# A change to a kernel

A Trainium2 kernel in raw Bass. Each change is traced through the code before it is run; then its result is given, and at the end why.

## The inputs

From the reference program:

~~~python
kernel_name = 'mk_conv_preact_d1_conv_nhwc256_868303'
_drawn_inputs = setup_inputs
def setup_inputs(seed: int = 0):
    np.random.seed(seed)
    _w = jnp.asarray
    def _rec_inputs():
        import jax
        import jax.numpy as jnp
        _gk = jax.random.key(seed)
        x = 7.22e-05 + 1 * jax.random.normal(jax.random.fold_in(_gk, 1), (32, 32, 32, 256), jnp.float32)
        return x
    x = _rec_inputs()
    def _L0_conv_setup():
        import jax, jax.numpy as jnp
        import numpy as np
        C = 256
        key = jax.random.key(seed)
        ks = jax.random.split(key, 9)
        B, H, W = (32, 32, 32)
        s = C ** (-0.5)
        inputs = jax.random.normal(ks[0], (B, H, W, C), jnp.float32)
        Wq = jax.random.normal(ks[1], (C, C), jnp.float32) * s
        Wk = jax.random.normal(ks[2], (C, C), jnp.float32) * s
        Wv = jax.random.normal(ks[3], (C, C), jnp.float32) * s
        Wo = jax.random.normal(ks[4], (C, C), jnp.float32) * s
        bq = jnp.zeros((C,), jnp.float32)
        bk = jnp.zeros((C,), jnp.float32)
        bv = jnp.zeros((C,), jnp.float32)
        bo = jnp.zeros((C,), jnp.float32)
        return {'inputs': inputs, 'Wq': Wq, 'bq': bq, 'Wk': Wk, 'bk': bk, 'Wv': Wv, 'bv': bv, 'Wo': Wo, 'bo': bo}
    _L0_conv_all = _L0_conv_setup()
    _L0_conv_in = {k: v for k, v in _L0_conv_all.items() if k in ('Wq', 'bq', 'Wk', 'bk', 'Wv', 'bv', 'Wo', 'bo', )}
    del _L0_conv_all
    return {
        "x": x,
        "L0_conv_Wq": _L0_conv_in["Wq"],
        "L0_conv_bq": _L0_conv_in["bq"],
        "L0_conv_Wk": _L0_conv_in["Wk"],
        "L0_conv_bk": _L0_conv_in["bk"],
        "L0_conv_Wv": _L0_conv_in["Wv"],
        "L0_conv_bv": _L0_conv_in["bv"],
        "L0_conv_Wo": _L0_conv_in["Wo"],
        "L0_conv_bo": _L0_conv_in["bo"],
    }
def setup_inputs(seed=0):
    import zlib
    import numpy as np
    out = dict(_drawn_inputs(seed))
    spreads = {'L0_conv_bq': (0.0, 0.8),
     'L0_conv_bk': (0.0, 0.8),
     'L0_conv_bv': (0.0, 0.1),
     'L0_conv_bo': (0.0, 0.1)}
    factors = {}
    for name, (base, spread) in spreads.items():
        noise = np.random.default_rng([zlib.crc32(name.encode()), seed]).standard_normal(out[name].shape)
        drawn = base * np.exp(spread * noise) if base else spread * noise
        out[name] = jnp.asarray(drawn.astype(out[name].dtype))
    for name, factor in factors.items():
        out[name] = (out[name] * factor).astype(out[name].dtype)
    return out
~~~

## The kernel

This version passes the check below.

~~~python
from contextlib import ExitStack
import concourse.bass as bass
from concourse import mybir
F32 = mybir.dt.float32
F32R = mybir.dt.float32r
ALU = mybir.AluOpType
ACT = mybir.ActivationFunctionType
AX_X = mybir.AxisListType.X
P = 128
GROUPS = 32
EPS = 1e-5
def attention_kernel(nc, x, x_turned, wq, bq, wk, bk, wv, bv, wo, bo, out):
    B, H, W, C = x.shape
    N = H * W
    T = N // P
    K = C // P
    CH = 2
    Q = N // CH
    TQ = Q // P
    GC = C // GROUPS
    PIECE = 2
    NP = T // PIECE
    SQ = 32
    NQ = P // SQ
    NG = SQ // GC
    QB = Q // SQ
    SB = 4
    VC = C + 2
    VROW = 272
    SCALE = float(C) ** -0.5
    x_v = x.rearrange("b h w c -> b (h w) c").rearrange("b (p t) c -> b p t c", t=T)
    out_v = out.rearrange("b h w c -> b (h w) c").rearrange("b (p t) c -> b p t c", t=T)
    with ExitStack() as ctx:
        def sb(name, shape, dt=F32):
            return ctx.enter_context(nc.sbuf_tensor(name, shape, dt))
        def sem(name):
            return ctx.enter_context(nc.semaphore(name))
        def banks(name, n):
            return [ctx.enter_context(nc.psum_tensor(f"{name}{i}", [P, 512], F32)) for i in range(n)]
        ps_s = banks("ps_s", SB)
        ps_o = banks("ps_o", TQ)
        ps_g = [ps_o[0], ps_o[1], ps_s[2], ps_s[3]]
        ps_turn = [ps_o[0], ps_o[1], ps_s[2]]
        ps_a, ps_vo, ps_gb, ps_ob, ps_idle = ps_s[0], ps_s[1], ps_s[3], ps_o[3], ps_o[2]
        ident = sb("ident", [P, P])
        ones = sb("ones", [P, P])
        a_hi = sb("a_hi", [P, K, C], F32R)
        a_lo = sb("a_lo", [P, K, C], F32R)
        x_t = sb("x_t", [P, K, N])
        h_hi = sb("h_hi", [P, K, N], F32R)
        h_lo = sb("h_lo", [P, K, N], F32R)
        g_hi = sb("g_hi", [P, K, N], F32R)
        g_lo = sb("g_lo", [P, K, N], F32R)
        v_lo = sb("v_lo", [P, T, C], F32R)
        sb("shift", [P, 8])
        p_hi = [sb(f"p_hi{c}", [P, T, Q], F32R) for c in range(CH)]
        p_lo = [sb(f"p_lo{c}", [P, T, Q], F32R) for c in range(CH)]
        vo_hi = sb("vo_hi", [P, K, C], F32R)
        vo_lo = sb("vo_lo", [P, K, C], F32R)
        v_rows = sb("v_rows", [P, T, VROW], F32R)
        v_hi = v_rows[:, :, 6:6 + VC]
        v_hi_chan = v_hi[:, :, VC - C:VC]
        minus_half = sb("minus_half", [P, NG])
        g_bias = sb("g_bias", [P, K])
        out_bias = sb("out_bias", [P, C])
        bn_parts = sb("bn_parts", [P, K, 2, 6])
        chan = sb("chan", [P, 2, SQ])
        chan_turned = sb("chan_turned", [P, 2, SQ])
        mean_sum = sb("mean_sum", [P, NG])
        dev = sb("dev", [P, NG, GC])
        dev2 = sb("dev2", [P, NG, GC])
        spread = sb("spread", [P, NG, GC])
        var_sum = sb("var_sum", [P, NG])
        g_var = sb("g_var", [P, NG])
        group_stats = sb("group_stats", [P, 2, NG])
        norm = sb("norm", [P, 2, SQ])
        s_buf = [sb(f"s_buf{c}", [P, T, Q]) for c in range(CH)]
        top2 = sb("top2", [P, 2, Q])
        top_turned = sb("top_turned", [P, Q])
        part_max = sb("part_max", [P, QB])
        parts = sb("parts", [SQ, NQ, QB])
        query_max = sb("query_max", [P, QB])
        row_max = sb("row_max", [P, Q])
        rden = sb("rden", [P, T])
        x_last = sb("x_last", [P, TQ, C])
        o_buf = [sb(f"o_buf{c}", [P, TQ, C]) for c in range(CH)]
        raw = s_buf[1][:, 0:4, :].rearrange("p w (k n) -> p w k n", k=K)
        turned = s_buf[1][:, 4:7, :].rearrange("p w (k n) -> p w k n", k=K)
        wo_sb = raw[:, 3, :, :]
        tail = s_buf[1][:, 7, :]
        bias_cols = tail[:, 0:2 * K]
        bq_col, bv_col = tail[:, 0:K], tail[:, K:2 * K]
        bo_row = tail[0:1, 8:8 + C]
        bias_rows = tail[0:2 * K, 8 + C:8 + C + P]
        weighed = o_buf[1][:, 0, :]
        wq_in = sem("wq_in")
        wk_in = sem("wk_in")
        bias_in = sem("bias_in")
        bias_turned_ps = sem("bias_turned_ps")
        bias_turned = sem("bias_turned")
        x_last_in = sem("x_last_in")
        x_last_done = sem("x_last_done")
        last_stored = sem("last_stored")
        wv_in = sem("wv_in")
        wo_in = sem("wo_in")
        const_step = sem("const_step")
        w_turned_ps = sem("w_turned_ps")
        w_turned = sem("w_turned")
        bias_sum = sem("bias_sum")
        fold_ps = sem("fold_ps")
        fold_hi = sem("fold_hi")
        g_bias_done = sem("g_bias_done")
        out_bias_done = sem("out_bias_done")
        fold_done = sem("fold_done")
        x_copied = [sem(f"x_copied{c}") for c in range(CH)]
        xt_landed = [sem(f"xt_landed{k}") for k in range(K)]
        bn_done = sem("bn_done")
        chan_done = sem("chan_done")
        chan_turned_done = sem("chan_turned_done")
        mean_step = sem("mean_step")
        spread_step = sem("spread_step")
        var_done = sem("var_done")
        rstd_done = sem("rstd_done")
        norm_done = sem("norm_done")
        first_h = sem("first_h")
        first_h_hi = sem("first_h_hi")
        first_h_lo = sem("first_h_lo")
        h_done = sem("h_done")
        h_hi_done = sem("h_hi_done")
        h_lo_done = sem("h_lo_done")
        g_ps = sem("g_ps")
        g_hi_done = sem("g_hi_done")
        g_lo_done = sem("g_lo_done")
        v_ps = sem("v_ps")
        v_hi_done = sem("v_hi_done")
        v_lo_done = sem("v_lo_done")
        s_ps = sem("s_ps")
        s_out = sem("s_out")
        top_step = sem("top_step")
        top_turned_done = sem("top_turned_done")
        part_max_done = sem("part_max_done")
        parts_gathered = sem("parts_gathered")
        query_max_done = sem("query_max_done")
        row_max_done = sem("row_max_done")
        diff_done = sem("diff_done")
        p_hi_done = sem("p_hi_done")
        p_done = sem("p_done")
        p_lo_done = sem("p_lo_done")
        o_ps = sem("o_ps")
        rden_done = sem("rden_done")
        o_out = sem("o_out")
        stored = [sem(f"stored{c}") for c in range(CH)]
        block = ctx.enter_context(nc.Block())
        def after(eng, semaphore, value):
            if not isinstance(value, int) or value > 0:
                eng.wait_ge(semaphore, value)
        def nothing(*_):
            pass
        FIRST_V = (2, 3, 0, 1)
        @block.sync
        def _(sp):
            def load_turned(b):
                after(sp, h_lo_done, b * 2)
                for k in range(K):
                    sp.dma_start(x_t[:, k, :], x_turned[b, k * P:(k + 1) * P, :]).then_inc(xt_landed[k], 16)
            def residual(b, c):
                after(sp, x_copied[c], b * 16)
                sp.dma_start(out_v[b, :, c * TQ:(c + 1) * TQ, :],
                             x_v[b, :, c * TQ:(c + 1) * TQ, :]).then_inc(x_copied[c], 16)
            def load_pairs(n, w, landed):
                sp.dma_start(raw[:, n, :, :], w.rearrange("(p k) n -> p k n", k=K)).then_inc(landed, 16)
            load_turned(0)
            load_pairs(0, wq, wq_in)
            load_pairs(1, wk, wk_in)
            load_pairs(2, wv, wv_in)
            sp.dma_start(raw[:, 3, :, :], wo.rearrange("(k p) n -> p k n", p=P)).then_inc(wo_in, 16)
            sp.dma_start(bias_rows[0:K, :], bq.rearrange("(k p) -> k p", p=P)).then_inc(bias_in, 16)
            sp.dma_start(bias_rows[K:2 * K, :], bv.rearrange("(k p) -> k p", p=P)).then_inc(bias_in, 16)
            sp.dma_start(bo_row, bo.rearrange("(a n) -> a n", a=1)).then_inc(bias_in, 16)
            load_turned(1)
            residual(0, 0)
            residual(0, 1)
            residual(1, 0)
            residual(1, 1)
            def body(b):
                load_turned(b + 1)
                residual(b + 1, 0)
                residual(b + 1, 1)
            def store_last_tiles():
                for j in range(TQ):
                    sp.wait_ge(o_out, B * 8 - TQ + (j + 1))
                    sp.dma_start(out_v[B - 1, :, TQ + j:TQ + j + 1, :],
                                 o_buf[1][:, j:j + 1, :]).then_inc(last_stored, 16)
            with sp.Fori(1, B - 2) as b:
                body(b)
            load_turned(B - 1)
            residual(B - 1, 0)
            sp.dma_start(x_last[:], x_v[B - 1, :, TQ:2 * TQ, :]).then_inc(x_last_in, 16)
            store_last_tiles()
            after(sp, x_copied[0], 16 * B)
            after(sp, x_copied[1], 16 * (B - 1))
            sp.wait_ge(last_stored, 16 * TQ)
            after(sp, stored[0], 16 * B)
            after(sp, stored[1], 16 * (B - 1))
        @block.gpsimd
        def _(pool):
            pool.memset(ident[:], 0.0).then_inc(const_step, 1)
            pool.memset(chan[:], 0.0).then_inc(const_step, 1)
            pool.memset(ones[:], 1.0).then_inc(const_step, 1)
            pool.memset(minus_half[:], -0.5).then_inc(const_step, 1)
            pool.memset(v_hi[:, :, 0:1].bitcast(F32), 1.0).then_inc(const_step, 1)
            pool.memset(v_hi[:, :, 1:VC - C].bitcast(F32), 0.0).then_inc(const_step, 1)
            pool.wait_ge(const_step, 6)
            pool.affine_select(out=ident[:], in_=ident[:], compare_op=ALU.not_equal, fill=1.0, base=0,
                               pattern=[[-1, P]], channel_multiplier=1).then_inc(const_step, 1)
            def store(b, c):
                after(pool, x_copied[c], b * 16 + 16)
                after(pool, o_out, b * 8 + (4 * c + 4))
                pool.dma_start(out_v[b, :, c * TQ:(c + 1) * TQ, :], o_buf[c][:],
                               accum_op=ALU.add).then_inc(stored[c], 16)
            def inverse_std(b):
                pool.wait_ge(var_done, b + 1)
                pool.tensor_tensor(group_stats[:, 1, :], g_var[:], minus_half[:], ALU.pow).then_inc(rstd_done, 1)
            inverse_std(0)
            inverse_std(1)
            store(0, 0)
            with pool.Fori(1, B - 1) as b:
                store(b - 1, 1)
                inverse_std(b + 1)
                store(b, 0)
            store(B - 2, 1)
            store(B - 1, 0)
        @block.scalar
        def _(act):
            def shift(b, k):
                act.wait_ge(norm_done, b + 1)
                nc.scalar.activation(x_t[:, k, :], x_t[:, k, :], ACT.Identity, bias=norm[:, 0, k:k + 1]).then_inc(h_done, 1)
            def h_parts(b):
                act.wait_ge(s_ps, b * 16)
                for k in range(K):
                    act.wait_ge(h_done, b * 2 + (k + 1))
                    nc.scalar.activation(h_hi[:, k, :], x_t[:, k, :], ACT.Identity,
                                         scale=norm[:, 1, k:k + 1]).then_inc(h_hi_done, 1)
            def first_h_part(k, c, ready, done):
                act.wait_ge(ready, k + 1)
                cols = slice(c * Q, (c + 1) * Q)
                nc.scalar.activation(h_hi[:, k, cols], x_t[:, k, cols], ACT.Copy).then_inc(done, 1)
            def g_part(b, i):
                act.wait_ge(g_ps, b * 4 + (i + 1))
                c, k = i // 2, i % 2
                nc.scalar.activation(g_hi[:, k, c * Q:(c + 1) * Q], ps_g[i][:], ACT.Identity,
                                     bias=g_bias[:, k:k + 1]).then_inc(g_hi_done, 1)
            def v_part(b, i, nth=None):
                act.wait_ge(v_ps, b * 4 + (i if nth is None else nth) + 1)
                nc.scalar.activation(v_hi_chan[:, 2 * i:2 * i + 2, :], ps_g[i][:].rearrange("p (t n) -> p t n", t=2),
                                     ACT.Copy).then_inc(v_hi_done, 1)
            def scores_out(b, c, m):
                after(act, p_lo_done, b * 8 + (4 * c + m // PIECE + 1 - 8))
                act.wait_ge(s_ps, b * 16 + (8 * c + m + 1))
                nc.scalar.activation(s_buf[c][:, m, :], ps_s[(8 * c + m) % SB][:], ACT.Copy).then_inc(s_out, 1)
            def exponentials_hi(b, c, i):
                rows = slice(i * PIECE, (i + 1) * PIECE)
                if i == 0:
                    after(act, o_ps, b * 8 + (4 * c + 4 - 8))
                act.wait_ge(diff_done, b * 8 + (4 * c + i + 1))
                nc.scalar.activation(p_hi[c][:, rows, :], s_buf[c][:, rows, :], ACT.Exp,
                                     scale=SCALE).then_inc(p_hi_done, 1)
            def exponentials(b, c, i):
                piece = s_buf[c][:, i * PIECE:(i + 1) * PIECE, :]
                nc.scalar.activation(piece, piece, ACT.Exp, scale=SCALE).then_inc(p_done, 1)
            def turned_out(n):
                act.wait_ge(w_turned_ps, n + 1)
                nc.scalar.activation(turned[:, n, :, :].rearrange("q j (p k) -> q j k p", k=K),
                                     ps_turn[n][:].rearrange("q (j k p) -> q j k p", j=K, k=K),
                                     ACT.Copy).then_inc(w_turned, 1)
            def fold_first(hi, ps, value):
                act.wait_ge(fold_ps, value)
                nc.scalar.activation(hi[:], ps[:].rearrange("p (k n) -> p k n", k=K), ACT.Copy).then_inc(fold_hi, 1)
            turned_out(0)
            turned_out(1)
            turned_out(2)
            first_h_part(0, 0, first_h, first_h_hi)
            first_h_part(1, 0, first_h, first_h_hi)
            fold_first(a_hi, ps_a, 1)
            act.wait_ge(bias_turned_ps, 1)
            nc.scalar.activation(bias_cols, ps_gb[:, 8:8 + 2 * K], ACT.Copy).then_inc(bias_turned, 1)
            fold_first(vo_hi, ps_vo, 2)
            act.wait_ge(fold_ps, 3)
            nc.scalar.activation(g_bias[:], ps_gb[:, 0:K], ACT.Copy).then_inc(g_bias_done, 1)
            first_h_part(0, 1, h_done, h_hi_done)
            first_h_part(1, 1, h_done, h_hi_done)
            act.wait_ge(g_bias_done, 1)
            for i in range(4):
                g_part(0, i)
            act.wait_ge(fold_ps, 4)
            nc.scalar.activation(out_bias[:], ps_ob[:, 0:C], ACT.Copy).then_inc(out_bias_done, 1)
            def softmax_beside(b, c, project):
                for i in range(NP - 1):
                    exponentials_hi(b, c, i)
                    if i == 1:
                        project(2)
                    exponentials(b, c, i)
                    if i == 0:
                        project(0)
                        project(1)
                    elif i == 1:
                        project(3)
            def last_exponentials(b, c):
                exponentials_hi(b, c, NP - 1)
                exponentials(b, c, NP - 1)
            def first_image():
                for m in range(T):
                    scores_out(0, 0, m)
                for nth, i in enumerate(FIRST_V):
                    v_part(0, i, nth)
                exponentials_hi(0, 0, 0)
                scores_out(0, 1, 0)
                exponentials(0, 0, 0)
                scores_out(0, 1, 1)
                exponentials_hi(0, 0, 1)
                scores_out(0, 1, 2)
                exponentials(0, 0, 1)
                scores_out(0, 1, 3)
                for i in (2, 3):
                    exponentials_hi(0, 0, i)
                    exponentials(0, 0, i)
                for m in range(4, T - 1):
                    scores_out(0, 1, m)
                shift(1, 0)
                scores_out(0, 1, T - 1)
                shift(1, 1)
                h_parts(1)
                g_part(1, 0)
                g_part(1, 1)
                exponentials_hi(0, 1, 0)
                g_part(1, 2)
                exponentials(0, 1, 0)
                g_part(1, 3)
                exponentials_hi(0, 1, 1)
                exponentials(0, 1, 1)
                scores_out(1, 0, 0)
                exponentials_hi(0, 1, 2)
                scores_out(1, 0, 1)
                exponentials(0, 1, 2)
                scores_out(1, 0, 2)
                scores_out(1, 0, 3)
                exponentials_hi(0, 1, 3)
                exponentials(0, 1, 3)
                for m in range(4, T):
                    scores_out(1, 0, m)
            def scores_first(b):
                scores_out(b, 0, 0)
                last_exponentials(b - 1, 1)
                for m in range(1, T):
                    scores_out(b, 0, m)
            def body(b):
                softmax_beside(b, 0, lambda i: v_part(b, i))
                scores_out(b, 1, 0)
                last_exponentials(b, 0)
                for m in range(1, T - 1):
                    scores_out(b, 1, m)
                shift(b + 1, 0)
                scores_out(b, 1, T - 1)
                shift(b + 1, 1)
                h_parts(b + 1)
                softmax_beside(b, 1, lambda i: g_part(b + 1, i))
            def last_image(b):
                scores_out(b, 0, 0)
                last_exponentials(b - 1, 1)
                for m in range(1, T):
                    scores_out(b, 0, m)
                scores_out(b, 1, 0)
                scores_out(b, 1, 1)
                scores_out(b, 1, 2)
                for i in range(NP):
                    exponentials_hi(b, 0, i)
                    exponentials(b, 0, i)
                    scores_out(b, 1, 3 + i)
                scores_out(b, 1, 7)
                for i in range(4):
                    v_part(b, i)
                for i in range(NP):
                    exponentials_hi(b, 1, i)
                    exponentials(b, 1, i)
            first_image()
            body(1)
            with act.Fori(2, B - 1) as b:
                scores_first(b)
                body(b)
            last_image(B - 1)
        @block.vector
        def _(dve):
            def channel_stats(b):
                for i in range(4):
                    h, k = i // 2, i % 2
                    if h == 0:
                        dve.wait_ge(xt_landed[k], b * 16 + 16)
                    nc.vector.bn_stats(bn_parts[:, k, h, :], x_t[:, k, h * Q:(h + 1) * Q]).then_inc(bn_done, 1)
            def first_part(k, h):
                nc.vector.bn_stats(bn_parts[:, k, h, :], x_t[:, k, h * Q:(h + 1) * Q]).then_inc(bn_done, 1)
            def channel_sum(k):
                nc.vector.bn_aggr(chan[:, :, k], bn_parts[:, k, :, :]).then_inc(chan_done, 1)
            def channel_sums(b):
                for k in range(K):
                    channel_sum(k)
            def by_group(buf):
                return buf[:].unsqueeze(2).broadcast_to([P, NG, GC])
            def group_means(b):
                dve.wait_ge(chan_done, b * 2 + 2)
                nc.vector.transpose(chan_turned[:].rearrange("p s c -> p (s c)"),
                                    chan[:].rearrange("p s c -> p (s c)")).then_inc(chan_turned_done, 1)
                dve.wait_ge(chan_turned_done, b + 1)
                nc.vector.tensor_reduce(mean_sum[:], chan_turned[:, 0, :].rearrange("p (g c) -> p g c", c=GC), AX_X,
                                        ALU.add).then_inc(mean_step, 1)
            def group_spread(b):
                dve.wait_ge(mean_step, b * 2 + 1)
                nc.vector.scalar_tensor_tensor(out=dev[:], in0=by_group(mean_sum), scalar=-1.0 / GC,
                                               in1=chan_turned[:, 0, :].rearrange("p (g c) -> p g c", c=GC),
                                               op0=ALU.mult, op1=ALU.add).then_inc(spread_step, 1)
                nc.vector.tensor_scalar(group_stats[:, 0, :], mean_sum[:], -1.0 / GC, None,
                                        ALU.mult).then_inc(mean_step, 1)
                dve.wait_ge(spread_step, b * 4 + 1)
                nc.vector.tensor_tensor(dev2[:], dev[:], dev[:], ALU.mult).then_inc(spread_step, 1)
                dve.wait_ge(spread_step, b * 4 + 2)
                nc.vector.tensor_tensor(spread[:], chan_turned[:, 1, :].rearrange("p (g c) -> p g c", c=GC), dev2[:],
                                        ALU.add).then_inc(spread_step, 1)
            def group_variance(b):
                dve.wait_ge(spread_step, b * 4 + 3)
                nc.vector.tensor_reduce(var_sum[:], spread[:], AX_X, ALU.add).then_inc(spread_step, 1)
                dve.wait_ge(spread_step, b * 4 + 4)
                nc.vector.tensor_scalar(g_var[:], var_sum[:], 1.0 / GC, EPS, ALU.mult, ALU.add).then_inc(var_done, 1)
            def turn_back(b):
                dve.wait_ge(mean_step, b * 2 + 2)
                dve.wait_ge(rstd_done, b + 1)
                nc.vector.transpose(norm[:].rearrange("p s (g c) -> p (s g) c", c=GC),
                                    group_stats[:].rearrange("p s g -> p (s g)").unsqueeze(2)
                                    .broadcast_to([P, 2 * NG, GC])).then_inc(norm_done, 1)
            def first_normalise(k, c, done):
                cols = slice(c * Q, (c + 1) * Q)
                nc.vector.tensor_scalar(x_t[:, k, cols], x_t[:, k, cols], norm[:, 0, k:k + 1], norm[:, 1, k:k + 1],
                                        ALU.add, ALU.mult).then_inc(done, 1)
            def first_h_rest(k, c, ready, done):
                cols = slice(c * Q, (c + 1) * Q)
                dve.wait_ge(ready, k + 1)
                nc.vector.tensor_tensor(h_lo[:, k, cols], x_t[:, k, cols], h_hi[:, k, cols].bitcast(F32),
                                        ALU.subtract).then_inc(done, 1)
            def h_rest(b, k):
                dve.wait_ge(h_hi_done, b * 2 + (k + 1))
                nc.vector.scalar_tensor_tensor(out=h_lo[:, k, :], in0=x_t[:, k, :], scalar=norm[:, 1, k:k + 1],
                                               in1=h_hi[:, k, :].bitcast(F32), op0=ALU.mult,
                                               op1=ALU.subtract).then_inc(h_lo_done, 1)
            def g_rest(b, i):
                c, k = i // 2, i % 2
                cols = slice(c * Q, (c + 1) * Q)
                dve.wait_ge(g_hi_done, b * 4 + (i + 1))
                nc.vector.scalar_tensor_tensor(out=g_lo[:, k, cols], in0=ps_g[i][:], scalar=g_bias[:, k:k + 1],
                                               in1=g_hi[:, k, cols].bitcast(F32), op0=ALU.add,
                                               op1=ALU.subtract).then_inc(g_lo_done, 1)
            def v_rest(b, i, nth=None):
                dve.wait_ge(v_hi_done, b * 4 + (i if nth is None else nth) + 1)
                nc.vector.tensor_tensor(v_lo[:, 2 * i:2 * i + 2, :], ps_g[i][:].rearrange("p (t n) -> p t n", t=2),
                                        v_hi_chan[:, 2 * i:2 * i + 2, :].bitcast(F32), ALU.subtract).then_inc(v_lo_done, 1)
            def maxima(b, c, step):
                s, top = s_buf[c], top2[:, 0, :]
                left, right, to, tiles = ((s[:, 0:2, :], s[:, 2:4, :], top2[:], 4),
                                          (top2[:], s[:, 4:6, :], top2[:], 6),
                                          (top, top2[:, 1, :], top, 6),
                                          (top, s[:, 6, :], top, 7),
                                          (top, s[:, 7, :], top, 8))[step]
                if step:
                    dve.wait_ge(top_step, b * 10 + (5 * c + step))
                dve.wait_ge(s_out, b * 16 + (8 * c + tiles))
                nc.vector.tensor_tensor(to, left, right, ALU.max).then_inc(top_step, 1)
            def part_maxima(b, c):
                dve.wait_ge(top_step, b * 10 + (5 * c + 5))
                nc.vector.transpose(top_turned[:], top2[:, 0, :]).then_inc(top_turned_done, 1)
                dve.wait_ge(top_turned_done, b * 2 + (c + 1))
                nc.vector.tensor_reduce(part_max[:], top_turned[:].rearrange("p (i k) -> p i k", k=SQ), AX_X,
                                        ALU.max).then_inc(part_max_done, 1)
            def query_maxima(b, c):
                dve.wait_ge(part_max_done, b * 2 + (c + 1))
                for a in range(NQ):
                    nc.vector.tensor_copy(parts[:, a, :], part_max[a * SQ:(a + 1) * SQ, :]).then_inc(parts_gathered, 1)
                dve.wait_ge(parts_gathered, (b * 2 + (c + 1)) * NQ)
                for a in range(NQ):
                    nc.vector.tensor_reduce(query_max[a * SQ:(a + 1) * SQ, :], parts[:].rearrange("p a i -> p i a"),
                                            AX_X, ALU.max).then_inc(query_max_done, 1)
            def row_maxima(b, c):
                dve.wait_ge(query_max_done, (b * 2 + (c + 1)) * NQ)
                nc.vector.transpose(row_max[:].rearrange("p (i k) -> p i k", k=SQ),
                                    query_max[:].unsqueeze(2).broadcast_to([P, QB, SQ])).then_inc(row_max_done, 1)
            def difference(b, c, i):
                piece = s_buf[c][:, i * PIECE:(i + 1) * PIECE, :]
                if i == 0:
                    dve.wait_ge(row_max_done, b * 2 + (c + 1))
                nc.vector.tensor_tensor(piece, piece, row_max[:].unsqueeze(1).broadcast_to([P, PIECE, Q]),
                                        ALU.subtract).then_inc(diff_done, 1)
            def p_rest(b, c, i):
                rows = slice(i * PIECE, (i + 1) * PIECE)
                if i == 0:
                    after(dve, o_ps, b * 8 + (4 * c + 4 - 8))
                dve.wait_ge(p_done, b * 8 + (4 * c + i + 1))
                nc.vector.tensor_tensor(p_lo[c][:, rows, :], s_buf[c][:, rows, :], p_hi[c][:, rows, :].bitcast(F32),
                                        ALU.subtract).then_inc(p_lo_done, 1)
            def finish(b, c, j, rows=None):
                t = c * TQ + j
                dve.wait_ge(o_ps, b * 8 + (4 * c + j + 1))
                nc.vector.reciprocal(rden[:, t:t + 1], ps_o[j][:, 0:1]).then_inc(rden_done, 1)
                if j == 0:
                    dve.wait_ge(out_bias_done, 1)
                    after(dve, stored[c], b * 16)
                dve.wait_ge(rden_done, b * 8 + (4 * c + j + 1))
                nc.vector.scalar_tensor_tensor(out=o_buf[c][:, j, :], in0=ps_o[j][:, VC - C:VC], scalar=rden[:, t:t + 1],
                                               in1=out_bias[:] if rows is None else rows, op0=ALU.mult, op1=ALU.add).then_inc(o_out, 1)
            def fold_rest(n, hi, lo, ps):
                dve.wait_ge(fold_hi, n + 1)
                nc.vector.tensor_tensor(lo[:], ps[:].rearrange("p (k n) -> p k n", k=K),
                                        hi[:].bitcast(F32), ALU.subtract).then_inc(fold_done, 1)
            dve.wait_ge(const_step, 7)
            dve.wait_ge(xt_landed[0], 16)
            first_part(0, 0)
            first_part(0, 1)
            dve.wait_ge(xt_landed[1], 16)
            first_part(1, 0)
            dve.wait_ge(bn_done, 2)
            channel_sum(0)
            first_part(1, 1)
            dve.wait_ge(bn_done, 4)
            channel_sum(1)
            group_means(0)
            group_spread(0)
            group_variance(0)
            turn_back(0)
            dve.wait_ge(norm_done, 1)
            first_normalise(0, 0, first_h)
            first_normalise(1, 0, first_h)
            first_h_rest(0, 0, first_h_hi, first_h_lo)
            first_h_rest(1, 0, first_h_hi, first_h_lo)
            fold_rest(0, a_hi, a_lo, ps_a)
            first_normalise(0, 1, h_done)
            first_normalise(1, 1, h_done)
            first_h_rest(0, 1, h_hi_done, h_lo_done)
            first_h_rest(1, 1, h_hi_done, h_lo_done)
            dve.wait_ge(g_bias_done, 1)
            g_rest(0, 0)
            dve.wait_ge(bias_turned, 1)
            dve.wait_ge(wo_in, 16)
            nc.vector.tensor_scalar(weighed, wo_sb[:, 0, :], bv_col[:, 0:1], None, ALU.mult).then_inc(bias_sum, 1)
            dve.wait_ge(bias_sum, 1)
            nc.vector.scalar_tensor_tensor(out=weighed, in0=wo_sb[:, 1, :], scalar=bv_col[:, 1:2], in1=weighed,
                                           op0=ALU.mult, op1=ALU.add).then_inc(bias_sum, 1)
            g_rest(0, 1)
            dve.wait_ge(bias_sum, 2)
            dve.wait_ge(bias_in, 16 * 3)
            nc.vector.tensor_tensor(weighed[0:1, :], weighed[0:1, :], bo_row, ALU.add).then_inc(bias_sum, 1)
            fold_rest(1, vo_hi, vo_lo, ps_vo)
            g_rest(0, 2)
            g_rest(0, 3)
            def first_image():
                channel_stats(1)
                dve.wait_ge(bn_done, 8)
                channel_sums(1)
                group_means(1)
                group_spread(1)
                group_variance(1)
                maxima(0, 0, 0)
                turn_back(1)
                for step in range(1, 5):
                    maxima(0, 0, step)
                part_maxima(0, 0)
                query_maxima(0, 0)
                row_maxima(0, 0)
                difference(0, 0, 0)
                v_rest(0, FIRST_V[0], 0)
                difference(0, 0, 1)
                v_rest(0, FIRST_V[1], 1)
                p_rest(0, 0, 0)
                difference(0, 0, 2)
                difference(0, 0, 3)
                p_rest(0, 0, 1)
                v_rest(0, FIRST_V[2], 2)
                v_rest(0, FIRST_V[3], 3)
                p_rest(0, 0, 2)
                p_rest(0, 0, 3)
                for step in range(5):
                    maxima(0, 1, step)
                finish(0, 0, 0)
                finish(0, 0, 1)
                h_rest(1, 0)
                h_rest(1, 1)
                part_maxima(0, 1)
                query_maxima(0, 1)
                row_maxima(0, 1)
                g_rest(1, 0)
                difference(0, 1, 0)
                g_rest(1, 1)
                difference(0, 1, 1)
                g_rest(1, 2)
                g_rest(1, 3)
                difference(0, 1, 2)
                p_rest(0, 1, 0)
                difference(0, 1, 3)
                finish(0, 0, 2)
                p_rest(0, 1, 1)
                finish(0, 0, 3)
                p_rest(0, 1, 2)
                maxima(1, 0, 0)
                p_rest(0, 1, 3)
                for step in range(1, 5):
                    maxima(1, 0, step)
            def softmax_beside(b, c, finish_tile, h_next, project, next_stats, next_sums):
                part_maxima(b, c)
                finish_tile(0)
                h_next(0)
                h_next(1)
                query_maxima(b, c)
                finish_tile(1)
                row_maxima(b, c)
                difference(b, c, 0)
                difference(b, c, 1)
                finish_tile(2)
                difference(b, c, 2)
                next_stats()
                project(0)
                next_sums()
                finish_tile(3)
                project(1)
                p_rest(b, c, 0)
                project(2)
                difference(b, c, 3)
                project(3)
                p_rest(b, c, 1)
                p_rest(b, c, 2)
                p_rest(b, c, 3)
            def scores_first(b):
                for step in range(5):
                    maxima(b, 0, step)
            def body(b):
                def next_stats():
                    channel_stats(b + 1)
                    dve.wait_ge(bn_done, b * 4 + 8)
                softmax_beside(b, 0, lambda j: finish(b - 1, 1, j), nothing, lambda i: v_rest(b, i),
                               next_stats, lambda: channel_sums(b + 1))
                group_means(b + 1)
                group_spread(b + 1)
                maxima(b, 1, 0)
                group_variance(b + 1)
                maxima(b, 1, 1)
                maxima(b, 1, 2)
                turn_back(b + 1)
                maxima(b, 1, 3)
                maxima(b, 1, 4)
                softmax_beside(b, 1, lambda j: finish(b, 0, j), lambda k: h_rest(b + 1, k),
                               lambda i: g_rest(b + 1, i), nothing, nothing)
            def last_image(b):
                for step in range(5):
                    maxima(b, 0, step)
                part_maxima(b, 0)
                query_maxima(b, 0)
                row_maxima(b, 0)
                difference(b, 0, 0)
                difference(b, 0, 1)
                difference(b, 0, 2)
                p_rest(b, 0, 0)
                difference(b, 0, 3)
                p_rest(b, 0, 1)
                p_rest(b, 0, 2)
                maxima(b, 1, 0)
                maxima(b, 1, 1)
                p_rest(b, 0, 3)
                for step in range(2, 5):
                    maxima(b, 1, step)
                finish(b - 1, 1, 0)
                part_maxima(b, 1)
                finish(b - 1, 1, 1)
                query_maxima(b, 1)
                finish(b - 1, 1, 2)
                row_maxima(b, 1)
                finish(b - 1, 1, 3)
                for i in range(4):
                    v_rest(b, i)
                difference(b, 1, 0)
                difference(b, 1, 1)
                finish(b, 0, 0)
                difference(b, 1, 2)
                p_rest(b, 1, 0)
                difference(b, 1, 3)
                finish(b, 0, 1)
                p_rest(b, 1, 1)
                p_rest(b, 1, 2)
                finish(b, 0, 2)
                p_rest(b, 1, 3)
                finish(b, 0, 3)
                dve.wait_ge(x_last_in, 16)
                nc.vector.tensor_tensor(x_last[:], x_last[:], out_bias[:].unsqueeze(1).broadcast_to([P, TQ, C]),
                                        ALU.add).then_inc(x_last_done, 1)
            first_image()
            body(1)
            with dve.Fori(2, B - 1) as b:
                scores_first(b)
                body(b)
            last_image(B - 1)
            dve.wait_ge(x_last_done, 1)
            for j in range(TQ):
                finish(B - 1, 1, j, x_last[:, j, :])
        @block.tensor
        def _(pe):
            def product(ps, pairs, sem_done, start=True, stop=True):
                for n, (stationary, moving) in enumerate(pairs):
                    last = nc.tensor.matmul(ps, stationary, moving, start=start and n == 0,
                                            stop=stop and n == len(pairs) - 1)
                if sem_done is not None:
                    last.then_inc(sem_done, 1)
            wq_t, wk_t, wv_t = (turned[:, n, :, :] for n in range(3))
            def turn_weight(n):
                for j in range(K):
                    for k in range(K):
                        last = nc.tensor.transpose(ps_turn[n][:, j * C + k * P:j * C + (k + 1) * P],
                                                   raw[:, n, k, j * P:(j + 1) * P], ident[:])
                last.then_inc(w_turned_ps, 1)
            def fold(ps, left_t, right):
                for k in range(K):
                    product(ps[:, k * C:(k + 1) * C],
                            [(left_t[:, j, k * P:(k + 1) * P], right[:, j, :]) for j in range(K)],
                            fold_ps if k == K - 1 else None)
            def project_g(b, first=False):
                if first:
                    pe.wait_ge(first_h_hi, 2)
                    pe.wait_ge(first_h_lo, 2)
                else:
                    pe.wait_ge(h_hi_done, b * 2 + 2)
                    pe.wait_ge(h_lo_done, b * 2 + 2)
                for i in range(4):
                    c, k = i // 2, i % 2
                    if first and i == 2:
                        pe.wait_ge(h_hi_done, 2)
                        pe.wait_ge(h_lo_done, 2)
                    if first and i == 3:
                        pe.wait_ge(g_bias_done, 1)
                    if i < 2:
                        after(pe, o_out, b * 8 + (i + 1 - 8))
                    elif i == 2:
                        after(pe, s_out, b * 16)
                    rows, cols = slice(k * P, (k + 1) * P), slice(c * Q, (c + 1) * Q)
                    if first and i == 0:
                        product(ps_g[i][:], [(a_hi[:, kk, rows], h[:, kk, cols]) for kk in range(K)
                                             for h in (h_hi, h_lo)], None, stop=False)
                        pe.wait_ge(fold_done, 1)
                        product(ps_g[i][:], [(a_lo[:, kk, rows], h_hi[:, kk, cols]) for kk in range(K)], g_ps,
                                start=False)
                        continue
                    product(ps_g[i][:], [(a[:, kk, rows], h[:, kk, cols]) for kk in range(K)
                                             for a, h in ((a_hi, h_hi), (a_hi, h_lo), (a_lo, h_hi))], g_ps)
            def project_v(b, scores_done=8, first=False):
                for i in FIRST_V if first else range(4):
                    if first and i >= 2:
                        pe.wait_ge(s_out, i + 5)
                    elif i < 2:
                        after(pe, o_out, b * 8 + (i + 1 - 4))
                    elif i == 2:
                        pe.wait_ge(s_out, b * 16 + scores_done)
                    for tt in range(2):
                        cols = slice((2 * i + tt) * P, (2 * i + tt + 1) * P)
                        product(ps_g[i][:, tt * C:(tt + 1) * C],
                                [(h[:, kk, cols], w[:, kk, :]) for kk in range(K)
                                 for h, w in ((h_hi, vo_hi), (h_hi, vo_lo), (h_lo, vo_hi))],
                                v_ps if tt == 1 else None)
            def scores(b, c, m, ahead_of_v=False, first_v=False):
                if m == 0:
                    pe.wait_ge(g_lo_done, b * 4 + (2 * c + 2))
                if m in (2, 3) and first_v:
                    pe.wait_ge(v_lo_done, FIRST_V.index(m) + 1)
                elif m in (2, 3) and not ahead_of_v:
                    pe.wait_ge(v_lo_done if c else g_lo_done, b * 4 + (m + 1))
                after(pe, s_out, b * 16 + (8 * c + m + 1 - SB))
                rows, cols = slice(m * P, (m + 1) * P), slice(c * Q, (c + 1) * Q)
                product(ps_s[(8 * c + m) % SB][:], [(h[:, kk, rows], g[:, kk, cols]) for kk in range(K)
                                                    for h, g in ((h_hi, g_hi), (h_hi, g_lo), (h_lo, g_hi))], s_ps)
            def attend(b, c, j, by_piece=False, last_block=False):
                if j == 0 and not by_piece:
                    pe.wait_ge(v_lo_done, b * 4 + 4)
                if j >= 2 or last_block:
                    after(pe, o_out, b * 8 + (4 * c + j + 1 - 4))
                ps, cols = ps_o[j], slice(j * P, (j + 1) * P)
                for m in range(T):
                    if j == 0 and m % PIECE == 0:
                        pe.wait_ge(p_lo_done, b * 8 + (4 * c + m // PIECE + 1))
                        if by_piece:
                            pe.wait_ge(v_lo_done, b * 4 + (m // PIECE + 1))
                    nc.tensor.matmul(ps[:, 0:VC], p_hi[c][:, m, cols], v_hi[:, m, :], start=m == 0, stop=False)
                    nc.tensor.matmul(ps[:, VC - C:VC], p_hi[c][:, m, cols], v_lo[:, m, :], start=False, stop=False)
                    last = nc.tensor.matmul(ps[:, 0:VC], p_lo[c][:, m, cols], v_hi[:, m, :], start=False,
                                            stop=m == T - 1)
                last.then_inc(o_ps, 1)
            pe.wait_ge(const_step, 7)
            def stay_awake(times):
                for _ in range(times):
                    nc.tensor.matmul(ps_idle[:, 0:P], ident[:], ones[:], start=True, stop=True)
            stay_awake(15)
            pe.wait_ge(wq_in, 16)
            turn_weight(0)
            pe.wait_ge(wk_in, 16)
            turn_weight(1)
            pe.wait_ge(wv_in, 16)
            turn_weight(2)
            pe.wait_ge(w_turned, 2)
            fold(ps_a, wq_t, wk_t)
            pe.wait_ge(bias_in, 16 * 3)
            nc.tensor.transpose(ps_gb[:, 8:8 + 2 * K], bias_rows, ident[0:2 * K, 0:2 * K]).then_inc(bias_turned_ps, 1)
            pe.wait_ge(w_turned, 3)
            pe.wait_ge(wo_in, 16)
            fold(ps_vo, wv_t, wo_sb)
            pe.wait_ge(bias_turned, 1)
            for k in range(K):
                product(ps_gb[:, k:k + 1], [(wk_t[:, j, k * P:(k + 1) * P], bq_col[:, j:j + 1]) for j in range(K)],
                        fold_ps if k == K - 1 else None)
            pe.wait_ge(fold_hi, 1)
            project_g(0, True)
            pe.wait_ge(bias_sum, 3)
            product(ps_ob[:, 0:C], [(ones[:], weighed)], fold_ps)
            pe.wait_ge(fold_done, 2)
            def body(b, first=False):
                for m in range(T):
                    scores(b, 0, m)
                if not first:
                    for j in range(TQ):
                        attend(b - 1, 1, j)
                project_v(b, first=first)
                for m in range(T):
                    scores(b, 1, m, first_v=first)
                for j in range(TQ):
                    attend(b, 0, j)
                project_g(b + 1)
            def last_image(b):
                for m in range(T):
                    scores(b, 0, m)
                for m in range(T):
                    scores(b, 1, m, True)
                for j in range(TQ):
                    attend(b - 1, 1, j)
                project_v(b, 16)
                for c in range(CH):
                    for j in range(TQ):
                        attend(b, c, j, c == 0, c == 1)
            body(0, True)
            with pe.Fori(1, B - 1) as b:
                body(b)
            last_image(B - 1)
_INS = ['x'] + [f'L0_conv_{n}' for n in ('Wq', 'bq', 'Wk', 'bk', 'Wv', 'bv', 'Wo', 'bo')]
_OUTS = [((32, 32, 32, 256), 'float32')]
def kernel(**inputs):
    import numpy as _np
    import concourse.bacc as _bacc
    from concourse import mybir as _mybir
    from concourse.bass_utils import run_bass_kernel_spmd as _run
    nc = _bacc.Bacc("TRN2", target_bir_lowering=False, num_devices=1)
    arrays, args = {}, []
    for name in _INS:
        a = _np.ascontiguousarray(inputs[name])
        arrays[f"in_{name}_dram"] = a
        args.append(nc.dram_tensor(f"in_{name}_dram", a.shape, _mybir.dt.from_np(a.dtype), kind="ExternalInput").ap())
    for i, (shape, dtype) in enumerate(_OUTS):
        dt = _mybir.dt.from_np(_np.dtype(dtype))
        args.append(nc.dram_tensor(f"out_{i}_dram", shape, dt, kind="ExternalOutput").ap())
    B, H, W, C = arrays["in_x_dram"].shape
    x_turned = arrays["in_x_dram"].reshape(B, P, H * W // P, C).transpose(0, 3, 2, 1).reshape(B, C, H * W)
    arrays["in_x_turned_dram"] = _np.ascontiguousarray(x_turned)
    turned = nc.dram_tensor("in_x_turned_dram", x_turned.shape, _mybir.dt.float32, kind="ExternalInput").ap()
    attention_kernel(nc, args[0], turned, *args[1:])
    r = _run(nc, [arrays], core_ids=[0])
    got = tuple(r.results[0][f"out_{i}_dram"] for i in range(len(_OUTS)))
    return got[0]
~~~

## The check

Each version is built for the chip and then run in the instruction-level simulator with its race detector on. The run must end, and the outputs must be finite and agree with the reference within bounds. A version can fail by a data race, a semaphore race, a deadlock, NaN or inf, wrong values, a read of memory that it has not written, or a refusal by the build. The simulator fills memory that was never written with NaN and refuses most reads of bytes that still belong to an earlier tile.

## Change 1, to the kernel above

~~~diff
--- before.py
+++ after.py
@@ -51,12 +51,12 @@
         h_lo = sb("h_lo", [P, K, N], F32R)
         g_hi = sb("g_hi", [P, K, N], F32R)
         g_lo = sb("g_lo", [P, K, N], F32R)
-        v_lo = sb("v_lo", [P, T, C], F32R)
-        sb("shift", [P, 8])
         p_hi = [sb(f"p_hi{c}", [P, T, Q], F32R) for c in range(CH)]
         p_lo = [sb(f"p_lo{c}", [P, T, Q], F32R) for c in range(CH)]
+        sb("shift", [P, 8])
         vo_hi = sb("vo_hi", [P, K, C], F32R)
         vo_lo = sb("vo_lo", [P, K, C], F32R)
+        v_lo = sb("v_lo", [P, T, C], F32R)
         v_rows = sb("v_rows", [P, T, VROW], F32R)
         v_hi = v_rows[:, :, 6:6 + VC]
         v_hi_chan = v_hi[:, :, VC - C:VC]
@@ -784,11 +784,17 @@
                 ps, cols = ps_o[j], slice(j * P, (j + 1) * P)
                 for m in range(T):
                     if j == 0 and m % PIECE == 0:
+                        pe.wait_ge(p_hi_done, b * 8 + (4 * c + m // PIECE + 1))
+                        if by_piece:
+                            pe.wait_ge(v_hi_done, b * 4 + (m // PIECE + 1))
+                    nc.tensor.matmul(ps[:, 0:VC], p_hi[c][:, m, cols], v_hi[:, m, :], start=m == 0, stop=False)
+                for m in range(T):
+                    if j == 0 and m % PIECE == 0 and by_piece:
+                        pe.wait_ge(v_lo_done, b * 4 + (m // PIECE + 1))
+                    nc.tensor.matmul(ps[:, VC - C:VC], p_hi[c][:, m, cols], v_lo[:, m, :], start=False, stop=False)
+                for m in range(T):
+                    if j == 0 and m % PIECE == 0:
                         pe.wait_ge(p_lo_done, b * 8 + (4 * c + m // PIECE + 1))
-                        if by_piece:
-                            pe.wait_ge(v_lo_done, b * 4 + (m // PIECE + 1))
-                    nc.tensor.matmul(ps[:, 0:VC], p_hi[c][:, m, cols], v_hi[:, m, :], start=m == 0, stop=False)
-                    nc.tensor.matmul(ps[:, VC - C:VC], p_hi[c][:, m, cols], v_lo[:, m, :], start=False, stop=False)
                     last = nc.tensor.matmul(ps[:, 0:VC], p_lo[c][:, m, cols], v_hi[:, m, :], start=False,
                                             stop=m == T - 1)
                 last.then_inc(o_ps, 1)
~~~

### Trace

1. The hunks.
- Hunk 1: `v_lo` moves from before `p_hi` to just before `v_rows`; the pad `shift` [P, 8] moves to after `p_lo`. Shapes unchanged; SBUF addresses change.
- Hunk 2: `attend` splits one loop over m into three: `p_hi`×`v_hi`, `p_hi`×`v_lo`, `p_lo`×`v_hi`, into `ps_o[j]`. New PE waits on `p_hi_done`, `v_hi_done`; waits on `v_lo_done`, `p_lo_done` move later; `o_ps` stays on the last matmul.

2. Hunk 1. The same tensors with the same sizes are allocated, so the byte total is unchanged apart from alignment. Every size is a multiple of 4 bytes (`shift` is 32 bytes), so element alignment, which the Trainium skill "SBUF — State Buffer" demands of operand starts, holds. All accesses go by name; T=8, VC=258, VROW=272, and `6:6 + VC` ends at 264, inside the row. No access relies on a neighbour.

3. `p_hi_done` count. `exponentials_hi` increments once per piece, on the activation that writes `p_hi[c][:, rows, :]`. Order on ACT: image 0: (0,0,0..3) gives 1..4, (0,1,0..3) gives 5..8. `body(1)`: (1,0,0..2) 9..11, `last_exponentials(1,0)` 12, (1,1,0..2) 13..15; `scores_first(2)` issues (1,1,3), 16. Last image: (30,1,3) 248, (31,0,·) 249..252, (31,1,·) 253..256. The new wait is `b * 8 + (4 * c + m // PIECE + 1)`: b=0,c=0,m=0 gives 1; b=15,c=1,m=6 gives 128; b=31,c=1,m=6 gives 256. Each value is the piece holding rows m, m+1. One engine increments, and the Trainium skill "PSUM — Partial Sum Buffer" calls the ScalarE queue strict FIFO, with increments attached to an instruction firing on its completion. The count identifies the piece.

4. `v_hi` reads. With `by_piece` false, `pe.wait_ge(v_lo_done, b * 4 + 4)` still stands at j == 0; `v_rest` waits on `v_hi_done` before each increment, so all `v_hi` and `v_lo` rows are covered. `by_piece` is true only for b=31, c=0: waits on `v_hi_done` are 125..128, met by `v_part(31, 0..3)`, writing rows 2i, 2i+1. Loop two waits on `v_lo_done` 125..128 for the same rows. The columns 0:2 of `v_hi` come from the memsets behind `const_step` 7.

5. Question: does PE now start writing `ps_o[0]` earlier than a reader of that bank finishes? The old first matmul at j == 0 stood behind a DVE semaphore, `p_lo_done`; now it stands behind ACT semaphores. `attend` skips the `o_out` wait for j < 2 unless `last_block`. Banks `ps_o[0]`, `ps_o[1]` are also `ps_g[0]`, `ps_g[1]`.
- `attend(b, 0, 0)` in `body`: last use is `project_v(b)`, read by `v_part` and `v_rest`; `v_lo_done >= b*4+4` covers all four. Closed.
- `attend(b-1, 1, 0)`: last use is `project_g(b)`, read by `g_part`/`g_rest(b, 0..1)`; `scores(b, 0, 0)` earlier waits `g_lo_done >= b*4+2`. `finish(b-1, 0, 0..1)` precedes: `project_g(b)` waited `o_out >= b*8-7`, `b*8-6`. Covered.
- `attend(31, 1, j)`: `last_block` waits `o_out >= 249+j`, unchanged.

6. The remaining case, `attend(31, 0, 0, True, False)`. `project_v(31, 16)` writes `ps_g[0]` = `ps_o[0]`. ACT `v_part(31, 0)` reads it and gives `v_hi_done` 125. DVE `v_rest(31, 0)` does `dve.wait_ge(v_hi_done, ...)` for 125, then reads `ps_g[0][:]`, all 512 columns, giving `v_lo_done` 125. Before the change, m=0 waited on `v_lo_done >= 125`. Now m=0 waits on `p_hi_done >= 249` and `v_hi_done >= 125` only, then writes `ps_o[0][:, 0:258]` with `start=True`. The first wait is skipped by `not by_piece`; the `o_out` wait is skipped by j=0, c=0. Any earlier PE wait past `v_rest(31, 0)`? `project_v` waits `o_out >= 245, 246` (`finish(30, 1, 0..1)`, issued before `v_rest` on DVE) and `s_out >= 512` (ACT). `p_hi_done` 249 implies `diff_done` 249, also earlier on DVE. The `v_lo_done` wait arrives only in loop two, after eight matmuls. The PE write and the DVE read of bank `ps_o[0]` are both released by the same increment, with nothing between them: a data race.

7. Bank `ps_o[1]` at j=1: loop two of j=0 has passed `v_lo_done` 126..128, so `v_rest(31, 1)` is done first.

8. Accumulation. `start=True` only on the first matmul, which covers 0:258; later ones add into subsets. The sum has the same 24 terms in another order. `stop` and `o_ps` sit on the last matmul, and the Trainium skill "TensorE: Matmul & The Clock Gate" states matmuls end in program order, so the `o_ps` waits guarding `p_hi`, `p_lo` rewrites hold.

9. Deadlock. Each new wait is implied by the old wait at the same place (`p_lo_done` after `p_done` after `p_hi_done`; `v_lo_done` after `v_hi_done`), so no cycle appears.

10. Weighing. Build, counts and images 0..30 check out. The one fault is step 6, an unordered write against read on every schedule; corrupted `v_lo` would only follow from it. The forecast is a data race on `ps_o[0]` in the last image.

Verdict before the run: it fails with a data race (chance of passing: 4 in 100).

### Result

The version failed with a data race.

~~~text
PsumBankConflict: PSUM bank conflict (core 0): DVE READ(ps_o0) and the earlier PE WRITE(ps_o0) both use PSUM bank 4, partitions 0-31, and nothing orders them: the earlier instruction is PE instruction #11370 and engine DVE is only synchronized with PE instructions through #11333.
Prior Instruction I-2700 :  PE Matmult wait:S[v_hi_done]>=125 out=[dt.float32@ps_o0_set:[[512, 128], [1, 258]]] in=[dt.float32r@v_rows_set+6:[[2176, 128], [1, 258]], dt.float32r@p_hi0_set:[[4096, 128], [1, 128]]] start_tensor_calc=True stop_tensor_calc=False tile_size=(128, 128) tile_position=(0, 0) 
Current Instruction I-1472 : DVE TensorTensor wait:S[v_hi_done]>=125 out=[dt.float32r@v_lo_set:[[2048, 128], [1, 512]]] in=[dt.float32@ps_o0_set:[[512, 128], [1, 512]], dt.float32@v_rows_set+8:[[2176, 128], [272, 2], [1, 256]]] op=AluOpType.subtract  update:S[v_lo_done]++1
~~~

## Trying a fix

Step 6 found it: PE #11370 is the first matmul of `attend(31, 0, 0, True, False)`, writing bank 4 (`ps_o0`), and the DVE subtract is `v_rest(31, 0)`; both wait only for `v_hi_done` 125. The first write must also wait for `v_lo_done` 125.

~~~diff
--- before.py
+++ after.py
@@ -778,6 +778,6 @@
                                                     for h, g in ((h_hi, g_hi), (h_hi, g_lo), (h_lo, g_hi))], s_ps)
             def attend(b, c, j, by_piece=False, last_block=False):
-                if j == 0 and not by_piece:
-                    pe.wait_ge(v_lo_done, b * 4 + 4)
+                if j == 0:
+                    pe.wait_ge(v_lo_done, b * 4 + (1 if by_piece else 4))
                 if j >= 2 or last_block:
                     after(pe, o_out, b * 8 + (4 * c + j + 1 - 4))
~~~

In the last image `v_lo_done` reaches 125 only when `v_rest(31, 0)` has read `ps_o[0]`, so the write follows the read. The other calls still wait for b * 4 + 4. Bank `ps_o[1]` stays covered by loop two of j = 0. DVE reaches that subtract without needing `attend(31, 0, 0)`, so no cycle arises. A fault hidden behind the first stays possible, but the recount of banks and counts shows none. Chance of passing: 95 in 100.

The patched version passed the check.

The pass confirms that ordering the first write of `attend(31, 0, 0)` behind `v_rest(31, 0)` cures the fault; the patched version was not run on a chip. The overlap that it removes, of that read with the first `p_hi`×`v_hi` matmuls into the same bank, was the fault itself; the waits for `v_lo_done` 126 to 128 and for `p_lo_done` stay where the change put them. The waits for 125 on `v_hi_done` and in loop two become redundant. The first loop's `v_hi_done` wait was another place to mend. "both wait only for `v_hi_done` 125": PE also waits for `p_hi_done` 249. "The other calls" holds for j = 0 alone.

## Why change 1 failed

The deciding rule comes from the message and from the Trainium skill "PSUM — Partial Sum Buffer": two engines on one bank and quadrant must be ordered by a semaphore, and a wait that covers only the inputs of a matmul does not do that for its output bank. Before the change, the per-piece wait on `v_lo_done` in the single loop also marked the end of the bank's last reader.

A chip could be harmed, depending on timing (not run): an overlap raises `PSUM_COLLISION`, and a matmul landing first overwrites columns from which `v_lo` is computed.

The trace in hindsight. Step 6 decided it and held: it named the write, the reader, the bank and the shared count before the run. Step 2 formed no byte total and left alignment padding open; the patched version's pass settles that the moved tensors build and fit. The trace named no second fault, and none showed once the first was cured: the patched version keeps the moved allocations, the three loops and the waits on `p_hi_done` and `v_hi_done`, in line with steps 3, 5, 8 and 9. Step 7 holds for it too, since the `v_lo_done` waits of loop two stay where the change put them.

To carry over. When a wait before the first matmul into a reused PSUM bank is swapped for an earlier semaphore that covers only the matmul's inputs, check whether the old wait also marked the end of the bank's last reader, on every flag path of the function, including the one taken only in the last trip.
